# Per-block output staging and a wider rolled loop on the scalar engine in a masked-attention kernel

A Trainium2 kernel in raw Bass, reviewed for correctness before it was run.

## The reference

~~~python
import numpy as np
import jax
import jax.numpy as jnp
def _softmax(x, axis=-1):
    return jax.nn.softmax(x, axis=axis)
def _gelu(x):
    return jax.nn.gelu(x, approximate=True)
def _silu(x):
    return jax.nn.silu(x)
def _sigmoid(x):
    return jax.nn.sigmoid(x)
def _layernorm(x, axis=-1, eps=1e-05):
    m = jnp.mean(x, axis=axis, keepdims=True)
    v = jnp.var(x, axis=axis, keepdims=True)
    return (x - m) / jnp.sqrt(v + eps)
def _scatter_add(tgt, idx, src, axis=0):
    return tgt.at[idx].add(src)
def _segment_sum(src, seg, n):
    return jax.ops.segment_sum(src, seg, n)
kernel_name = 'mk_rec_standalone_d1_rec_r8_fbc810'
def setup_inputs(seed: int=0):
    np.random.seed(seed)
    _w = jnp.asarray
    def _rec_inputs():
        import jax
        import jax.numpy as jnp
        _rk = jax.random.key(seed)
        r_target_key = -0.00154741 + 1.00114 * jax.random.normal(jax.random.fold_in(_rk, 1), (512, 64), jnp.float32)
        r_item_keys = -0.00010897 + 0.999902 * jax.random.normal(jax.random.fold_in(_rk, 2), (512, 200, 64), jnp.float32)
        r_item_values = 0.000157846 + 1.00013 * jax.random.normal(jax.random.fold_in(_rk, 3), (512, 200, 64), jnp.float32)
        r_mask = jax.random.randint(jax.random.fold_in(_rk, 4), (512, 200), 0, 2, jnp.int32)
        return (r_target_key, r_item_keys, r_item_values, r_mask)
    r_target_key, r_item_keys, r_item_values, r_mask = _rec_inputs()
    def _L0_rec_setup():
        import jax, jax.numpy as jnp
        import numpy as np
        B, L, D = (512, 200, 64)
        key = jax.random.key(seed)
        ks = jax.random.split(key, 7)
        target_key = jax.random.normal(ks[0], (B, D), dtype=jnp.float32)
        item_keys = jax.random.normal(ks[1], (B, L, D), dtype=jnp.float32)
        item_values = jax.random.normal(ks[2], (B, L, D), dtype=jnp.float32)
        mask = jax.random.randint(ks[3], (B, L), 0, 2, dtype=jnp.int32)
        scale = 1.0 / np.sqrt(D)
        W_target = jax.random.uniform(ks[4], (D, D), jnp.float32, -scale, scale)
        W_item = jax.random.uniform(ks[5], (D, D), jnp.float32, -scale, scale)
        W_value = jax.random.uniform(ks[6], (D, D), jnp.float32, -scale, scale)
        return {'target_key': target_key, 'item_keys': item_keys, 'item_values': item_values, 'mask': mask, 'W_target': W_target, 'W_item': W_item, 'W_value': W_value}
    _L0_rec_all = _L0_rec_setup()
    _L0_rec_in = {k: v for k, v in _L0_rec_all.items() if k in ('W_target', 'W_item', 'W_value')}
    del _L0_rec_all
    return {'r_target_key': r_target_key, 'r_item_keys': r_item_keys, 'r_item_values': r_item_values, 'r_mask': r_mask, 'L0_rec_W_target': _L0_rec_in['W_target'], 'L0_rec_W_item': _L0_rec_in['W_item'], 'L0_rec_W_value': _L0_rec_in['W_value']}
def reference(r_target_key, r_item_keys, r_item_values, r_mask, L0_rec_W_target, L0_rec_W_item, L0_rec_W_value):
    import jax
    import jax.numpy as jnp
    def _L0_rec_ref(target_key, item_keys, item_values, mask, W_target, W_item, W_value):
        import jax, jax.numpy as jnp
        import numpy as np
        B, L, D = (512, 200, 64)
        scaler = jnp.float32(D) ** 0.5
        q = target_key @ W_target.T
        k = jnp.einsum('bld,ed->ble', item_keys, W_item)
        v = jnp.einsum('bld,ed->ble', item_values, W_value)
        scores = jnp.einsum('bd,bld->bl', q, k) / scaler
        scores = scores + -100000000.0 * (1.0 - mask.astype(scores.dtype))
        w = jax.nn.softmax(scores, axis=1)
        return jnp.einsum('bl,bld->bd', w, v)
    y = _L0_rec_ref(r_target_key, r_item_keys, r_item_values, r_mask, L0_rec_W_target, L0_rec_W_item, L0_rec_W_value)
    return y
_drawn_inputs = setup_inputs
def setup_inputs(seed=0):
    import zlib
    import numpy as np
    out = dict(_drawn_inputs(seed))
    spreads = {}
    factors = {}
    for name, (base, spread) in spreads.items():
        noise = np.random.default_rng([zlib.crc32(name.encode()), seed]).standard_normal(out[name].shape)
        drawn = base * np.exp(spread * noise) if base else spread * noise
        out[name] = jnp.asarray(drawn.astype(out[name].dtype))
    for name, factor in factors.items():
        out[name] = (out[name] * factor).astype(out[name].dtype)
    return out
~~~

## The kernel before

This version passed the check below.

~~~python
from contextlib import ExitStack
import concourse.bass as bass
from concourse import mybir
ALU = mybir.AluOpType
ACT = mybir.ActivationFunctionType
F32 = mybir.dt.float32
AX_X = mybir.AxisListType.X
P = 128
CH = 8
TB = P // CH
BT = 8
GT = 4
GB = BT // GT
JW = 4
PT = 2
POOL_SLOTS = (2, 6)
VECTOR_SLOTS = (2, 5)
FIRST_TILES = 2
LAST_SPLIT = 16
MASKED = 1.0e8
def masked_attention_kernel(nc, target_cols, keys, values, mask_rows, w_target, w_item, w_value_cols, out):
    B, L, D = keys.shape
    JL = L // CH
    NW = -(-JL // JW)
    NT = B // TB
    NBLK = NT // BT
    UB = BT * TB
    R = PT * TB
    NPAIR = BT // PT
    NPOOL = len(POOL_SLOTS)
    NVEC = BT - NPOOL
    assert JL * CH == L and NT % BT == 0 and UB == P and R * JW == P and NBLK >= 3
    assert JL - (NW - 1) * JW == 1 and BT * D == 512
    keys_tiled = keys.rearrange("(t b) (c j) d -> t (b c) (j d)", b=TB, c=CH)
    values_tiled = values.rearrange("(t b) (c j) d -> t (b c) (j d)", b=TB, c=CH)
    out_blocks = out.rearrange("(n u) d -> n u d", u=UB)
    def vector_products(i, s):
        return NVEC * i + len([x for x in range(s + 1) if x not in POOL_SLOTS])
    def pool_products(i, s):
        return NPOOL * i + len([x for x in range(s + 1) if x in POOL_SLOTS])
    with ExitStack() as ctx:
        def sb(name, shape, dt=F32):
            return ctx.enter_context(nc.sbuf_tensor(name, shape, dt))
        def psum(name, shape):
            return ctx.enter_context(nc.psum_tensor(name, shape, F32))
        def sem(name):
            return ctx.enter_context(nc.semaphore(name))
        key_ring = sb("key_ring", [P, BT, JL * D])
        value_ring = sb("value_ring", [P, BT, JL * D])
        ident = sb("ident", [P, P])
        own_user = sb("own_user", [P, TB])
        fold = sb("fold", [P, R])
        ones = sb("ones", [P, 1])
        w_target_sb = sb("w_target_sb", [D, D])
        w_item_sb = sb("w_item_sb", [D, D])
        w_value_t = sb("w_value_t", [D, D])
        w_both = sb("w_both", [D, D])
        target_t = sb("target_t", [D, NBLK, UB])
        target_rep = sb("target_rep", [D, NBLK, UB, CH])
        query_first = sb("query_first", [P, BT, D])
        query_pool = sb("query_pool", [P, NBLK, NPOOL, D])
        mask_sb = sb("mask_sb", [P, NT, JL], mask_rows.dtype)
        mask_bias = sb("mask_bias", [P, NT, JL])
        product = sb("product", [P, JL, D])
        product_pool = sb("product_pool", [P, NPOOL, JL, D])
        scores = sb("scores", [P, BT, JL])
        chunk_max = sb("chunk_max", [P, BT])
        user_max = sb("user_max", [GT, TB])
        user_max_rep = sb("user_max_rep", [GT, TB, CH])
        expd = sb("expd", [P, BT, JL])
        exp_sum = sb("exp_sum", [P, BT])
        weights = sb("weights", [P, BT, NW * JW, R])
        partial = sb("partial", [P, len(VECTOR_SLOTS) + 1, D])
        exp_sum_own = sb("exp_sum_own", [P, BT, TB])
        context = sb("context", [P, 2, D])
        context_t = sb("context_t", [D, UB])
        inv_sum = sb("inv_sum", [P, 1])
        result = sb("result", [P, D])
        ps_query = psum("ps_query", [P, NBLK - 1, BT, D])
        ps_context = psum("ps_context", [P, 2, 512])
        ps_small = psum("ps_small", [P, 512])
        ps_out = psum("ps_out", [P, 512])
        ps_max_t = ps_small[0:GT, 0:P]
        ps_max_back = ps_small[:, P:P + GT]
        ps_sum = ps_small[:, P + GT:P + GT + 1]
        ps_w_both = ps_small[0:D, 256:256 + D]
        ps_context_t = ps_out[0:D, 0:UB]
        ps_project = ps_out[:, UB:UB + D]
        s_targets = sem("s_targets")
        s_weights = sem("s_weights")
        s_w_value = sem("s_w_value")
        s_mask = sem("s_mask")
        s_key = [sem(f"s_key{s}") for s in range(BT)]
        s_value = [sem(f"s_value{s}") for s in range(BT)]
        s_value_rest = sem("s_value_rest")
        s_fill = sem("s_fill")
        s_ident = sem("s_ident")
        s_own = sem("s_own")
        s_ones = sem("s_ones")
        s_fold = sem("s_fold")
        s_both = sem("s_both")
        s_both_copied = sem("s_both_copied")
        s_rep = sem("s_rep")
        s_rep_first = sem("s_rep_first")
        s_query_first = sem("s_query_first")
        s_query_first_copied = sem("s_query_first_copied")
        s_query = sem("s_query")
        s_query_pool = sem("s_query_pool")
        s_mask_bias = sem("s_mask_bias")
        s_product = sem("s_product")
        s_product_pool = sem("s_product_pool")
        s_scores = sem("s_scores")
        s_biased = sem("s_biased")
        s_chunk_max = sem("s_chunk_max")
        s_max_t = sem("s_max_t")
        s_user_max = sem("s_user_max")
        s_user_max_rep = sem("s_user_max_rep")
        s_max_back = sem("s_max_back")
        s_shifted = sem("s_shifted")
        s_exp = sem("s_exp")
        s_spread = sem("s_spread")
        s_sum_own = sem("s_sum_own")
        s_value_product = sem("s_value_product")
        s_partial = sem("s_partial")
        s_weighted = sem("s_weighted")
        s_context = sem("s_context")
        s_context_t = sem("s_context_t")
        s_folded = sem("s_folded")
        s_context_t_copied = sem("s_context_t_copied")
        s_sum = sem("s_sum")
        s_inv_sum = sem("s_inv_sum")
        s_project = sem("s_project")
        s_result = sem("s_result")
        s_stored = sem("s_stored")
        block = ctx.enter_context(nc.Block())
        @block.sync
        def _(sp):
            def load_key(i, s, first):
                if not first and s in POOL_SLOTS:
                    sp.wait_ge(s_product_pool, pool_products(i - 1, s))
                elif not first:
                    sp.wait_ge(s_product, vector_products(i - 1, s))
                sp.dma_start(key_ring[:, s, :], keys_tiled[i * BT + s]).then_inc(s_key[s], 16)
            def load_value(i, s, first):
                if not first:
                    sp.wait_ge(s_weighted, BT * (i - 1) + s + 1)
                sp.dma_start(value_ring[:, s, :], values_tiled[i * BT + s]).then_inc(s_value[s], 16)
            load_key(0, 0, True)
            sp.dma_start(w_target_sb[:], w_target).then_inc(s_weights, 16)
            sp.dma_start(w_item_sb[:], w_item).then_inc(s_weights, 16)
            sp.dma_start(target_t[:], target_cols.rearrange("d (n u) -> d n u", u=UB)).then_inc(s_targets, 16)
            for s in range(1, BT):
                load_key(0, s, True)
            for s in range(BT):
                load_key(1, s, False)
                load_value(0, s, True)
            with sp.Fori(2, NBLK) as i:
                for s in range(BT):
                    load_key(i, s, False)
                    load_value(i - 1, s, False)
            for s in range(BT - 1):
                load_value(NBLK - 1, s, False)
            sp.wait_ge(s_weighted, BT * (NBLK - 1))
            cut = LAST_SPLIT * D
            sp.dma_start(value_ring[:, BT - 1, 0:cut], values_tiled[NT - 1][:, 0:cut]).then_inc(s_value[BT - 1], 16)
            sp.dma_start(value_ring[:, BT - 1, cut:], values_tiled[NT - 1][:, cut:]).then_inc(s_value_rest, 16)
        @block.gpsimd
        def _(pool):
            nc.gpsimd.memset(ident[:], 0.0).then_inc(s_fill, 1)
            pool.wait_ge(s_fill, 1)
            nc.gpsimd.affine_select(out=ident[:], in_=ident[:], compare_op=ALU.not_equal, fill=1.0, base=0,
                                    pattern=[[-1, P]], channel_multiplier=1).then_inc(s_ident, 1)
            nc.gpsimd.memset(own_user[:], 1.0).then_inc(s_fill, 1)
            pool.wait_ge(s_fill, 2)
            nc.gpsimd.affine_select(out=own_user[:], in_=own_user[:], compare_op=ALU.is_ge, fill=0.0, base=0,
                                    pattern=[[-CH, TB]], channel_multiplier=1).then_inc(s_fill, 1)
            pool.wait_ge(s_fill, 3)
            nc.gpsimd.affine_select(out=own_user[:], in_=own_user[:], compare_op=ALU.is_ge, fill=0.0, base=CH - 1,
                                    pattern=[[CH, TB]], channel_multiplier=-1).then_inc(s_own, 1)
            nc.gpsimd.memset(weights[:], 0.0).then_inc(s_fill, 1)
            pool.wait_ge(s_own, 1)
            pool.wait_ge(s_fill, 4)
            def multiply(i, n, first):
                s = POOL_SLOTS[n]
                pool.wait_ge(s_key[s], 16 * (i + 1))
                if first:
                    pool.wait_ge(s_query_first_copied, 2)
                    query = query_first[:, s:s + 1, :].to_broadcast([P, JL, D])
                else:
                    pool.wait_ge(s_scores, BT * (i - 1) + s + 1)
                    pool.wait_ge(s_query_pool, NBLK - 1)
                    query = query_pool[:, bass.ds(i, 1), n, :].to_broadcast([P, JL, D])
                keys_s = key_ring[:, s, :].rearrange("p (j d) -> p j d", d=D)
                nc.gpsimd.tensor_tensor(product_pool[:, n], keys_s, query, ALU.mult).then_inc(s_product_pool, 1)
            def spread(i, h, first):
                g = GB * i + h
                pool.wait_ge(s_exp, GT * (g + 1))
                for s in range(h * GT, h * GT + GT):
                    if not first:
                        pool.wait_ge(s_weighted, BT * (i - 1) + s + 1)
                    users = slice(s % PT * TB, s % PT * TB + TB)
                    nc.gpsimd.tensor_tensor(
                        weights[:, s, 0:JL, users], expd[:, s, :].unsqueeze(2).to_broadcast([P, JL, TB]),
                        own_user[:].unsqueeze(1).to_broadcast([P, JL, TB]), ALU.mult).then_inc(s_spread, 1)
                rows = slice(h * GT, h * GT + GT)
                if not first:
                    pool.wait_ge(s_sum, i)
                nc.gpsimd.tensor_tensor(
                    exp_sum_own[:, rows, :], exp_sum[:, rows].unsqueeze(2).to_broadcast([P, GT, TB]),
                    own_user[:].unsqueeze(1).to_broadcast([P, GT, TB]), ALU.mult).then_inc(s_sum_own, 1)
            multiply(0, 0, True)
            multiply(0, 1, True)
            spread(0, 0, True)
            multiply(1, 0, False)
            spread(0, 1, True)
            multiply(1, 1, False)
            spread(1, 0, False)
            with pool.Fori(2, NBLK) as i:
                multiply(i, 0, False)
                spread(i - 1, 1, False)
                multiply(i, 1, False)
                spread(i, 0, False)
            spread(NBLK - 1, 1, False)
        @block.scalar
        def _(act):
            act.dma_start(w_value_t[:], w_value_cols).then_inc(s_w_value, 16)
            act.dma_start(mask_sb[:], mask_rows).then_inc(s_mask, 16)
            act.wait_ge(s_both, 1)
            nc.scalar.mul(w_both[:], ps_w_both, float(D) ** -0.5).then_inc(s_both_copied, 1)
            act.wait_ge(s_targets, 16)
            for i in range(1, NBLK):
                nc.scalar.copy(target_rep[:, i], target_t[:, i].unsqueeze(2).to_broadcast([D, UB, CH])) \
                    .then_inc(s_rep, 1)
            for n, tiles in enumerate((slice(0, FIRST_TILES), slice(FIRST_TILES, BT))):
                act.wait_ge(s_query_first, n + 1)
                nc.scalar.copy(query_first[:, tiles, :],
                               ps_context[:, n, 0:(tiles.stop - tiles.start) * D].rearrange("p (s d) -> p s d", d=D)) \
                    .then_inc(s_query_first_copied, 1)
            step = POOL_SLOTS[1] - POOL_SLOTS[0]
            for i in range(1, NBLK):
                act.wait_ge(s_query, i)
                nc.scalar.copy(query_pool[:, i], ps_query[:, i - 1, POOL_SLOTS[0]::step, :]).then_inc(s_query_pool, 1)
            def exponentials(i, h, first):
                g = GB * i + h
                act.wait_ge(s_shifted, g + 1)
                if not first:
                    act.wait_ge(s_sum_own, g + 1 - GB)
                for s in range(h * GT, h * GT + GT):
                    nc.scalar.activation(expd[:, s, :], scores[:, s, :], ACT.Exp,
                                         accum_out=exp_sum[:, s:s + 1]).then_inc(s_exp, 1)
            def take_out(i, n, first, last_block=False):
                skipped = len([x for x in VECTOR_SLOTS if last_block and x < PT * (n + 1)])
                act.wait_ge(s_weighted, BT * i + PT * (n + 1) - skipped)
                if not (first and n < 2):
                    act.wait_ge(s_context_t, NPAIR * i + n - 1)
                for j in range(JW):
                    rows = slice(j * R, j * R + R)
                    nc.scalar.copy(context[rows, n % 2, :], ps_context[rows, n % 2, j * D:(j + 1) * D]) \
                        .then_inc(s_context, 1)
            def finish(i, first):
                act.wait_ge(s_context_t, NPAIR * (i + 1))
                nc.scalar.copy(context_t[:], ps_context_t).then_inc(s_context_t_copied, 1)
                act.wait_ge(s_project, i + 1)
                act.wait_ge(s_inv_sum, i + 1)
                if not first:
                    act.wait_ge(s_stored, 16 * i)
                nc.scalar.activation(result[:], ps_project, ACT.Copy, scale=inv_sum[:, 0:1]).then_inc(s_result, 1)
                act.wait_ge(s_result, i + 1)
                act.dma_start(out_blocks[i], result[:]).then_inc(s_stored, 16)
            def body(i, first):
                take_out(i - 1, 0, first)
                exponentials(i - 1, 1, first)
                take_out(i - 1, 1, first)
                take_out(i - 1, 2, first)
                exponentials(i, 0, False)
                take_out(i - 1, 3, first)
            exponentials(0, 0, True)
            body(1, True)
            finish(0, True)
            body(2, False)
            with act.Fori(3, NBLK) as i:
                finish(i - 2, False)
                body(i, False)
            finish(NBLK - 2, False)
            exponentials(NBLK - 1, 1, False)
            for n in range(NPAIR):
                take_out(NBLK - 1, n, False, True)
            act.wait_ge(s_folded, len(VECTOR_SLOTS) + 1)
            finish(NBLK - 1, False)
            act.wait_ge(s_stored, 16 * NBLK)
        @block.vector
        def _(dve):
            nc.vector.memset(ones[:], 1.0).then_inc(s_ones, 1)
            dve.wait_ge(s_ident, 1)
            nc.vector.tensor_reduce(fold[:], ident[:].rearrange("p (j r) -> p r j", r=R), AX_X, ALU.add) \
                .then_inc(s_fold, 1)
            dve.wait_ge(s_targets, 16)
            nc.vector.tensor_copy(target_rep[:, 0], target_t[:, 0].unsqueeze(2).to_broadcast([D, UB, CH])) \
                .then_inc(s_rep_first, 1)
            dve.wait_ge(s_mask, 16)
            nc.vector.tensor_scalar(mask_bias[:], mask_sb[:], -1.0, MASKED, ALU.add, ALU.mult).then_inc(s_mask_bias, 1)
            def score(i, s, first):
                t = BT * i + s
                if s in POOL_SLOTS:
                    dve.wait_ge(s_product_pool, pool_products(i, s))
                    prod = product_pool[:, POOL_SLOTS.index(s)]
                else:
                    dve.wait_ge(s_key[s], 16 * (i + 1))
                    if first:
                        dve.wait_ge(s_query_first_copied, 1 if s < FIRST_TILES else 2)
                        query = query_first[:, s:s + 1, :].to_broadcast([P, JL, D])
                    else:
                        if s == 0:
                            dve.wait_ge(s_query_pool, NBLK - 1)
                        query = ps_query[:, bass.ds(i - 1, 1), s, :].to_broadcast([P, JL, D])
                    if not (first and s == 0):
                        dve.wait_ge(s_scores, t)
                    keys_s = key_ring[:, s, :].rearrange("p (j d) -> p j d", d=D)
                    nc.vector.tensor_tensor(product[:], keys_s, query, ALU.mult).then_inc(s_product, 1)
                    dve.wait_ge(s_product, vector_products(i, s))
                    prod = product[:]
                if not first and s % GT == 0:
                    dve.wait_ge(s_exp, BT * (i - 1) + s + GT)
                nc.vector.tensor_reduce(scores[:, s, :], prod, AX_X, ALU.add).then_inc(s_scores, 1)
            def bias_and_chunk_max(i, h):
                g = GB * i + h
                rows = slice(h * GT, h * GT + GT)
                dve.wait_ge(s_scores, GT * (g + 1))
                if isinstance(i, int) and g == 0:
                    dve.wait_ge(s_mask_bias, 1)
                nc.vector.tensor_tensor(scores[:, rows, :], scores[:, rows, :],
                                        mask_bias[:, bass.ds(g * GT, GT), :], ALU.add).then_inc(s_biased, 1)
                dve.wait_ge(s_biased, g + 1)
                nc.vector.tensor_reduce(chunk_max[:, rows], scores[:, rows, :], AX_X, ALU.max).then_inc(s_chunk_max, 1)
            def user_maxima(g):
                dve.wait_ge(s_max_t, g + 1)
                nc.vector.tensor_reduce(user_max[:], ps_max_t.rearrange("t (b c) -> t b c", c=CH), AX_X,
                                        ALU.max).then_inc(s_user_max, 1)
                dve.wait_ge(s_user_max, g + 1)
                nc.vector.tensor_copy(user_max_rep[:], user_max[:].unsqueeze(2).to_broadcast([GT, TB, CH])) \
                    .then_inc(s_user_max_rep, 1)
            def shift(g, h):
                rows = slice(h * GT, h * GT + GT)
                dve.wait_ge(s_max_back, g + 1)
                nc.vector.tensor_tensor(scores[:, rows, :], scores[:, rows, :],
                                        ps_max_back.unsqueeze(2).to_broadcast([P, GT, JL]),
                                        ALU.subtract).then_inc(s_shifted, 1)
            def invert_sums(i, first):
                dve.wait_ge(s_sum, i + 1)
                if not first:
                    dve.wait_ge(s_result, i)
                nc.vector.reciprocal(inv_sum[:], ps_sum).then_inc(s_inv_sum, 1)
            def step(i, s, first, second):
                score(i, s, first)
                if s == 0 and not first:
                    user_maxima(GB * i - 1)
                if s == 1 and not first:
                    shift(GB * i - 1, GB - 1)
                if s == GT:
                    user_maxima(GB * i)
                if s == 1 + GT:
                    shift(GB * i, 0)
                if s == BT - 1 and not first:
                    invert_sums(i - 1, second)
                if s % GT == GT - 1:
                    bias_and_chunk_max(i, s // GT)
            for s in range(BT):
                step(0, s, True, False)
            for s in range(BT):
                step(1, s, False, True)
            with dve.Fori(2, NBLK) as i:
                for s in range(BT):
                    step(i, s, False, False)
            user_maxima(GB * NBLK - 1)
            shift(GB * NBLK - 1, GB - 1)
            def sum_values(n, s, items):
                dve.wait_ge(s_exp, BT * (NBLK - 1) + s + 1)
                if n == 0:
                    dve.wait_ge(s_scores, NT)
                else:
                    dve.wait_ge(s_partial, n)
                count = items.stop - items.start
                nc.vector.tensor_tensor(
                    product[:, items, :], value_ring[:, s, :].rearrange("p (j d) -> p j d", d=D)[:, items, :],
                    expd[:, s, items].unsqueeze(2).to_broadcast([P, count, D]), ALU.mult).then_inc(s_value_product, 1)
                dve.wait_ge(s_value_product, n + 1)
                nc.vector.tensor_reduce(partial[:, n, :], product[:, items, :].rearrange("p j d -> p d j"), AX_X,
                                        ALU.add).then_inc(s_partial, 1)
            for n, s in enumerate(VECTOR_SLOTS):
                dve.wait_ge(s_value[s], 16 * NBLK)
                sum_values(n, s, slice(0, JL))
            invert_sums(NBLK - 1, False)
            dve.wait_ge(s_value_rest, 16)
            sum_values(len(VECTOR_SLOTS), BT - 1, slice(LAST_SPLIT, JL))
        @block.tensor
        def _(pe):
            pe.wait_ge(s_weights, 32)
            nc.tensor.matmul(ps_w_both, w_target_sb[:], w_item_sb[:], start=True, stop=True).then_inc(s_both, 1)
            def query(dst, i, s):
                return nc.tensor.matmul(dst, target_rep[:, i, s * TB:(s + 1) * TB, :].rearrange("d b c -> d (b c)"),
                                        w_both[:], start=True, stop=True)
            pe.wait_ge(s_both_copied, 1)
            pe.wait_ge(s_rep_first, 1)
            for n, tiles in enumerate((range(FIRST_TILES), range(FIRST_TILES, BT))):
                for s in tiles:
                    c = (s - tiles.start) * D
                    last = query(ps_context[:, n, c:c + D], 0, s)
                last.then_inc(s_query_first, 1)
            for i in range(1, NBLK):
                pe.wait_ge(s_rep, i)
                for s in range(BT):
                    last = query(ps_query[:, i - 1, s, :], i, s)
                last.then_inc(s_query, 1)
            every_four = [*range(NW - 2), NW - 1, NW - 2]
            def weigh_values(i, s, first, start=None, stop=None, fours=every_four):
                start = s % PT == 0 if start is None else start
                stop = s % PT == PT - 1 if stop is None else stop
                pe.wait_ge(s_value[s], 16 * (i + 1))
                pe.wait_ge(s_spread, BT * i + s + 1)
                if start and not (first and s < 2 * PT):
                    pe.wait_ge(s_context, JW * (NPAIR * i + s // PT - 1))
                for k in fours:
                    cols = slice(k * JW * D, min((k + 1) * JW, JL) * D)
                    last = nc.tensor.matmul(
                        ps_context[:, s // PT % 2, 0:cols.stop - cols.start],
                        weights[:, s, k * JW:(k + 1) * JW, :].rearrange("p j r -> p (j r)"),
                        value_ring[:, s, cols], start=(k == fours[0] and start), stop=(k == fours[-1] and stop))
                last.then_inc(s_weighted, 1)
            def fold_context(i, n, first):
                pe.wait_ge(s_context, JW * (NPAIR * i + n + 1))
                if n == 0 and not first:
                    pe.wait_ge(s_result, i)
                nc.tensor.matmul(ps_context_t[:, n * R:(n + 1) * R], context[:, n % 2, :], fold[:],
                                 start=True, stop=True).then_inc(s_context_t, 1)
            def fold_last_context(n):
                pe.wait_ge(s_context, JW * (NPAIR * (NBLK - 1) + n + 1))
                if n == 0:
                    pe.wait_ge(s_result, NBLK - 1)
                for s in range(n * PT, (n + 1) * PT):
                    if s not in VECTOR_SLOTS:
                        last = nc.tensor.matmul(ps_context_t[:, s * TB:(s + 1) * TB], context[:, n % 2, :],
                                                fold[:, s % PT * TB:(s % PT + 1) * TB], start=True, stop=(s < BT - 1))
                last.then_inc(s_context_t, 1)
            def fold_partial(n, s):
                pe.wait_ge(s_partial, n + 1)
                nc.tensor.matmul(ps_context_t[:, s * TB:(s + 1) * TB], partial[:, n, :], own_user[:],
                                 start=(s < BT - 1), stop=True).then_inc(s_folded, 1)
            def project(i):
                pe.wait_ge(s_context_t_copied, i + 1)
                nc.tensor.matmul(ps_project, context_t[:], w_value_t[:], start=True, stop=True).then_inc(s_project, 1)
            def turn_maxima(g, h):
                pe.wait_ge(s_chunk_max, g + 1)
                nc.tensor.matmul(ps_max_t, chunk_max[:, h * GT:(h + 1) * GT], ident[:],
                                 start=True, stop=True).then_inc(s_max_t, 1)
            def turn_back(g):
                pe.wait_ge(s_user_max_rep, g + 1)
                nc.tensor.matmul(ps_max_back, user_max_rep[:].rearrange("t b c -> t (b c)"), ident[0:GT, 0:GT],
                                 start=True, stop=True).then_inc(s_max_back, 1)
            def sum_by_user(i, shifted):
                pe.wait_ge(s_sum_own, GB * (i + 1))
                pe.wait_ge(s_shifted, shifted)
                nc.tensor.matmul(ps_sum, exp_sum_own[:].rearrange("p s b -> p (s b)"), ones[:],
                                 start=True, stop=True).then_inc(s_sum, 1)
            def body(i, first):
                for s in range(BT):
                    if s == 0:
                        turn_maxima(GB * i - 1, GB - 1)
                    if s == 1:
                        turn_back(GB * i - 1)
                    if s == GT:
                        turn_maxima(GB * i, 0)
                    if s == 1 + GT:
                        turn_back(GB * i)
                    if s == 2 + GT:
                        sum_by_user(i - 1, GB * i + 1)
                    weigh_values(i - 1, s, first)
                    if s % PT == 0 and s > 0:
                        fold_context(i - 1, s // PT - 1, first)
                    if s == 0 and not first:
                        fold_context(i - 2, NPAIR - 1, False)
                    if s == 1 and not first:
                        project(i - 2)
            pe.wait_ge(s_ident, 1)
            pe.wait_ge(s_own, 1)
            pe.wait_ge(s_fold, 1)
            pe.wait_ge(s_ones, 1)
            pe.wait_ge(s_w_value, 16)
            turn_maxima(0, 0)
            turn_back(0)
            body(1, True)
            with pe.Fori(2, NBLK) as i:
                body(i, False)
            turn_maxima(GB * NBLK - 1, GB - 1)
            weigh_values(NBLK - 1, 0, False)
            fold_context(NBLK - 2, NPAIR - 1, False)
            turn_back(GB * NBLK - 1)
            weigh_values(NBLK - 1, 1, False)
            project(NBLK - 2)
            for s in range(2, BT - 1):
                if s not in VECTOR_SLOTS:
                    alone = s // PT in [x // PT for x in VECTOR_SLOTS]
                    weigh_values(NBLK - 1, s, False, True if alone else None, True if alone else None)
                if s % PT == 1:
                    fold_last_context(s // PT - 1)
            sum_by_user(NBLK - 1, GB * NBLK)
            fold_last_context(NPAIR - 2)
            for n, s in enumerate(VECTOR_SLOTS):
                fold_partial(n, s)
            weigh_values(NBLK - 1, BT - 1, False, fours=range(LAST_SPLIT // JW))
            fold_last_context(NPAIR - 1)
            fold_partial(len(VECTOR_SLOTS), BT - 1)
            project(NBLK - 1)
def kernel(**inputs):
    import numpy as np
    import concourse.bacc as bacc
    from concourse.bass_utils import run_bass_kernel_spmd
    target, mask = np.asarray(inputs["r_target_key"]), np.asarray(inputs["r_mask"])
    arrays = {
        "target_cols": target.T,
        "keys": inputs["r_item_keys"],
        "values": inputs["r_item_values"],
        "mask_rows": mask.reshape(mask.shape[0] // TB, P, mask.shape[1] // CH).transpose(1, 0, 2),
        "w_target": inputs["L0_rec_W_target"],
        "w_item": inputs["L0_rec_W_item"],
        "w_value_cols": np.asarray(inputs["L0_rec_W_value"]).T,
    }
    arrays = {name: np.ascontiguousarray(a) for name, a in arrays.items()}
    nc = bacc.Bacc("TRN2", target_bir_lowering=False, num_devices=1)
    args = [nc.dram_tensor(name, a.shape, mybir.dt.from_np(a.dtype), kind="ExternalInput").ap()
            for name, a in arrays.items()]
    out = nc.dram_tensor("out", target.shape, F32, kind="ExternalOutput").ap()
    masked_attention_kernel(nc, *args, out)
    r = run_bass_kernel_spmd(nc, [arrays], core_ids=[0])
    return r.results[0]["out"]
~~~

## The change

The change gives the projected output one staging slot per block of 128 users. `result` becomes `[P, NBLK, D]`, so the scalar engine need not wait for the previous block's store before it scales the next block. Without the `s_stored` wait, `finish` needs no first-trip case. The peeled `finish(0)` and `body(2)` therefore join the rolled loop, which now starts at 2, and one wait at the end covers all four stores.

~~~diff
--- before.py
+++ after.py
@@ -74,9 +74,9 @@
         exp_sum_own = sb("exp_sum_own", [P, BT, TB])
         context = sb("context", [P, 2, D])
         context_t = sb("context_t", [D, UB])
         inv_sum = sb("inv_sum", [P, 1])
-        result = sb("result", [P, D])
+        result = sb("result", [P, NBLK, D])
         ps_query = psum("ps_query", [P, NBLK - 1, BT, D])
         ps_context = psum("ps_context", [P, 2, 512])
         ps_small = psum("ps_small", [P, 512])
         ps_out = psum("ps_out", [P, 512])
@@ -256,18 +256,16 @@
                 for j in range(JW):
                     rows = slice(j * R, j * R + R)
                     nc.scalar.copy(context[rows, n % 2, :], ps_context[rows, n % 2, j * D:(j + 1) * D]) \
                         .then_inc(s_context, 1)
-            def finish(i, first):
+            def finish(i):
                 act.wait_ge(s_context_t, NPAIR * (i + 1))
                 nc.scalar.copy(context_t[:], ps_context_t).then_inc(s_context_t_copied, 1)
                 act.wait_ge(s_project, i + 1)
                 act.wait_ge(s_inv_sum, i + 1)
-                if not first:
-                    act.wait_ge(s_stored, 16 * i)
-                nc.scalar.activation(result[:], ps_project, ACT.Copy, scale=inv_sum[:, 0:1]).then_inc(s_result, 1)
+                nc.scalar.activation(result[:, bass.ds(i, 1), :].rearrange("p n d -> p (n d)"), ps_project, ACT.Copy, scale=inv_sum[:, 0:1]).then_inc(s_result, 1)
                 act.wait_ge(s_result, i + 1)
-                act.dma_start(out_blocks[i], result[:]).then_inc(s_stored, 16)
+                act.dma_start(out_blocks[i], result[:, bass.ds(i, 1), :].rearrange("p n d -> p (n d)")).then_inc(s_stored, 16)
             def body(i, first):
                 take_out(i - 1, 0, first)
                 exponentials(i - 1, 1, first)
                 take_out(i - 1, 1, first)
@@ -275,19 +273,17 @@
                 exponentials(i, 0, False)
                 take_out(i - 1, 3, first)
             exponentials(0, 0, True)
             body(1, True)
-            finish(0, True)
-            body(2, False)
-            with act.Fori(3, NBLK) as i:
-                finish(i - 2, False)
+            with act.Fori(2, NBLK) as i:
+                finish(i - 2)
                 body(i, False)
-            finish(NBLK - 2, False)
+            finish(NBLK - 2)
             exponentials(NBLK - 1, 1, False)
             for n in range(NPAIR):
                 take_out(NBLK - 1, n, False, True)
             act.wait_ge(s_folded, len(VECTOR_SLOTS) + 1)
-            finish(NBLK - 1, False)
+            finish(NBLK - 1)
             act.wait_ge(s_stored, 16 * NBLK)
         @block.vector
         def _(dve):
             nc.vector.memset(ones[:], 1.0).then_inc(s_ones, 1)
~~~

## The check

The check is the build for the chip, then a run in the instruction-level simulator with its race detector on. The run must end, and the outputs must be finite and agree with the reference within bounds. The ways it can end:

A. it passes
B. a data race: two accesses to the same memory (SBUF, PSUM or DRAM) that nothing orders, a PSUM bank conflict among them
C. a semaphore race: a wait that different increments can meet, or an increment or clear that is not ordered with a wait and can change what the wait sees
D. deadlock or hang: instructions wait on each other for ever, whether the build finds the cycle, the simulator stops, or the run times out
E. NaN or inf turns up in an output or on the way
F. wrong values: finite, but they differ from the reference by more than the check allows
G. a read of memory that was never written or still holds another tile's data, or an access out of bounds
H. the build refuses the kernel: no space, an operand or instruction that the hardware rules do not allow, or a check of the builder such as low-precision accumulation
I. the chip stops the program with an error

## The review, before the run

The constants are TB = 16, NT = 32, NBLK = 4, NPAIR = 4 and D = 64. Only the scalar stream and the shape of `result` change.

**Trip order.** The old stream was finish(0), body(2), then one trip of `Fori(3, 4)` with finish(1) and body(3), then finish(2). The new `Fori(2, NBLK)` runs i = 2 and 3, giving finish(0), body(2), finish(1), body(3). finish(2) follows, and finish(3) closes the stream. The order and arguments are identical, so no wait cycle can appear, and removing a wait cannot add one.

**`result`.** ACT writes slot i through `result[:, bass.ds(i, 1), :]`, and the store of slot i reads it. `act.wait_ge(s_result, i + 1)` stands between the two. Each slot is written once in the whole run: 0 and 1 in the loop, 2 and 3 after it. The removed `act.wait_ge(s_stored, 16 * i)` protected only the reuse of a single slot, and there is no reuse now. In each partition the slots occupy bytes 0–255, 256–511, 512–767 and 768–1023, which are disjoint.

**`out`.** Up to four stores may now be in flight without mutual order. They write `out_blocks[0]` to `out_blocks[3]`, which are disjoint groups of 128 rows.

**`s_stored`.** Four stores add 16 each, for 64 in total. The only remaining wait is `act.wait_ge(s_stored, 16 * NBLK)`, also 64, so it passes only when every store has landed. No intermediate count can be met by a later store's partial increments, because no intermediate wait is left. `s_weights` already uses this form: two loads and one wait for 32.

**`s_result`.** The counts are unchanged, one increment per finish. PE's `pe.wait_ge(s_result, i)` in `fold_context` and DVE's `dve.wait_ge(s_result, i)` in `invert_sums` see the same values as before.

**`ps_out` bank.** It holds both `ps_context_t` and `ps_project`.
- The copy to `context_t` precedes `project` through `s_context_t_copied`.
- The read of `ps_project` precedes the next block's first fold through `s_result`.
- Neither order used `s_stored`, so ACT arriving earlier opens no bank conflict.

**`context_t`.** finish(i) waits for `s_project >= i + 1`, so PE has read it before the next finish overwrites it.

**`inv_sum`.** DVE rewrites it only after `s_result >= i`, and ACT reads it only after `s_inv_sum >= i + 1`.

**Other orderings that `s_stored` might have carried.** A store's completion orders its own read of `result` and its own write of `out`. No other buffer depended on it.

**Shapes.** The slice has steps `[NBLK*D, 1·D, 1]` and counts `[128, 1, 64]`. `rearrange("p n d -> p (n d)")` merges a size-1 dimension of step 64 with 64 contiguous elements. The result is `[128, 64]`, matching `ps_project` and `out_blocks[i]`. The partition stays in dim 0.

**Runtime offsets.** i - 2 is 0 or 1 in the loop, so nothing leaves the tensor. Elsewhere `ps_query[:, bass.ds(i - 1, 1), s, :]` already uses a register slice on chip. `mask_bias[:, bass.ds(g * GT, GT), :]` also covers integer starts, as the calls after the loop need.

**Space.** `result` grows from 256 to 1024 bytes per partition. The two rings take 102,400 bytes, `weights` 28,672, `product` and `product_pool` 19,200, and `target_rep` 16,384. All tensors together come to about 186,500 bytes, under the roughly 208 KiB the Trainium skill's SBUF page gives as usable. PSUM is untouched.

**Numerics and initialisation.** The arithmetic is the same, and every slot is fully written before its store.

**Least trusted place.** It is the store whose SBUF source and DRAM destination both have register offsets, with a `rearrange` on the register slice. The earlier kernel had a register offset on only one side of a DMA. It also had no register-addressed on-chip write. The risk is a builder refusal or an over-cautious footprint. Nothing in the code points to either, and the addresses are concrete when simulated.

Chances: A 89%, B 3%, C 2%, D 1%, E 0.5%, F 1%, G 0.5%, H 2.5%, I 0.5%.

Forecast: A

## The result

The version passed the check.

## Which parts matter

Each of these was run through the same check:

- the change without its part at lines 78 to 78 (from `result = sb("result", [P, D])`) of the kernel before: was refused by the build ("IndexError: too many indices for AP: access pattern is 2-dimensional, but 3 were indexed /   line 528, in kernel: masked_attention_kernel(nc, *args, out) /   line 224, in masked_attention_kernel: @block.scalar")

## Why

**The staging slots.** `result` is now `[P, NBLK, D]`. Each finish writes through `result[:, bass.ds(i, 1), :]`. The stream runs finish(0) and finish(1) in the loop (`finish(i - 2)` for i = 2 and 3), then `finish(NBLK - 2)` and `finish(NBLK - 1)`. Slots 0 to 3 are each written once, so no write can land on a slot whose store is still reading. The deleted line `act.wait_ge(s_stored, 16 * i)` guarded exactly that reuse.

Within one slot, `act.wait_ge(s_result, i + 1)` stands between the activation and the `dma_start`.

**The run with a part left out.** Without the new shape the build refuses the kernel: "IndexError: too many indices for AP: access pattern is 2-dimensional, but 3 were indexed". The shape and the new indexing therefore go together. That run stops before any instruction is simulated, so it says nothing about races. Dropping the wait while keeping one slot and `result[:]` would let finish(1) overwrite `result` with nothing ordering it after the store of block 0. By the code that is a data race; not run.

**The shared store semaphore.** Four stores add 16 each to `s_stored`. The only wait left is `act.wait_ge(s_stored, 16 * NBLK)`, which is 64, the full total. An intermediate wait, such as 16 with several stores in flight, could be met by increments from different stores. The Trainium skill's page "DMA: Bandwidth & Descriptors" warns of this. None is left in the code.

**The wider loop.** The old order was finish(0), body(2), finish(1), body(3), finish(2). `Fori(2, NBLK)` has two trips, and with `finish(NBLK - 2)` after it gives the same sequence, so every count reached on `s_result`, `s_context` and `s_exp` is unchanged. Starting at 3 after removing the peeled pair would have skipped finish(0) and body(2), leaving other engines' waits short; not run.

**The `ps_out` bank.** It holds `ps_context_t` and `ps_project`. PE's next first fold waits in `pe.wait_ge(s_result, i)`, or `pe.wait_ge(s_result, NBLK - 1)` in the last block, so ACT has finished reading `ps_project`. The copy into `context_t` comes before `project` through `s_context_t_copied`. Neither order went through `s_stored`.

**`context_t` and `inv_sum`.** ACT overwrites `context_t` only after an earlier finish waited for `s_project`. DVE rewrites `inv_sum` only after `dve.wait_ge(s_result, i)`.

**Offsets, shape and space.** The slice has counts 128, 1 and 64, and merging the size-1 dimension gives `[128, 64]`. All SBUF tensors come to about 186,500 bytes per partition. The pass shows that the builder takes a register offset on both sides of the store and in an activation output.

**Not settled.** No run keeps the new shape and restores the wait, or keeps the new shape and the peeled trip. Whether the overlap saves any time is not shown. Other values of `NBLK` were not run.

## On a chip

Nothing shown ran on a chip, so real DMA timing with several stores in flight, and any gain from dropping the wait, stay open. The skill's DMA page says that a DMA's data has landed once its full 16 has arrived, and 64 is the full count of all four stores; that the slots and output rows are disjoint rests on the code.

## The review in hindsight

The forecast was right. The deciding step was to ask what the deleted wait had protected and to answer it with slots: "The removed `act.wait_ge(s_stored, 16 * i)` protected only the reuse of a single slot, and there is no reuse now." The review then counted all four finishes onto slots 0 to 3 and checked that the order of finishes and bodies was the same as before. Counting the remaining wait as 64 closed the shared-semaphore question.

The least trusted place, the store with register offsets on both sides, was built and simulated without complaint. That doubt was fair: the kernel before held no example of it, and nothing shown before the run settled it. The remark that "the addresses are concrete when simulated" was not backed by any line; the pass agrees with it but does not prove it in general.

## What to carry to other kernels

When a change deletes a wait, name every order it gave; where that is a buffer reuse, show by counting trips that the reuse is gone. If DMAs that share one semaphore are then allowed in flight together, check that each remaining wait on it is for their full total, or give each DMA its own semaphore, since a partial count can be met by increments from different DMAs. When a peeled trip is folded into a loop, write out the old and new sequences and compare them.
